# A change to a kernel

A Trainium2 kernel in raw Bass. Each change is traced through the code before it is run; then its result is given, and at the end why.

## The inputs

From the reference program:

~~~python
kernel_name = 'mk_adaln_d1_jaxref_r4_ea7bb2'
~~~

The reference program's inputs, by name, type and shape:

~~~text
L0_attn_X: float32 [2, 2048, 1024]
L0_attn_Wq: float32 [1024, 1024]
L0_attn_Wk: float32 [1024, 256]
L0_attn_Wv: float32 [1024, 256]
L0_attn_Wo: float32 [1024, 1024]
L0_ffn_W: float32 [1024, 1024]
L0_ffn_b: float32 [1024]
L0_ffn_A: float32 [64, 1024]
L0_ffn_B: float32 [1024, 64]
L0_ffn_gate_w: float32 [4, 1024]
L0_ffn_gate_b: float32 [4]
L0_c: float32 [2, 1024]
L0_wmod: float32 [1024, 6144]
~~~

## The kernel

This version passes the check below. Parts that the changes do not touch are left out, as marked.

~~~python
from contextlib import ExitStack
import numpy as np
import concourse.bass as bass
from concourse import mybir
F32 = mybir.dt.float32
F32R = mybir.dt.float32r
BF16 = mybir.dt.bfloat16
ALU = mybir.AluOpType
ACT = mybir.ActivationFunctionType
AX = mybir.AxisListType
P = 128
B, T, C = 2, 2048, 1024
H, HKV, D = 32, 8, 32
G = H // HKV
KB = C // P
CH = 512
NCH = T // CH
TT = CH // P
NT = T // P
KV = HKV * D
NG = B * HKV
RANKS = (8, 16, 32, 64)
RMAX = RANKS[-1]
NR = len(RANKS)
XW = RMAX + NR
EPS = 1e-5
MASKED = -1e30
SCALE = float(D) ** -0.5
SWAP = [(i + D // 2) % D for i in range(D)]
MOD_COLS = 256
PIECE = KB * MOD_COLS
MOD_BLKS = MOD_COLS // P
def wait_alone(eng, sem, value, met):
    if not isinstance(value, int):
        value = eng.to_reg(value)
    eng.wait_ge(*met)
    eng.wait_ge(sem, value)
def f32(ap):
    return ap.bitcast(F32)
def rows(ap, k=KB):
    return ap.rearrange("(k p) n -> p k n", p=P)
def project(nc, io, scratch, mod):
    QS, KS, VS, GATES = scratch["q"], scratch["k"], scratch["v"], scratch["gates"]
    NSTAGE = 3
    first_mod = 2 * C // MOD_COLS
    in_loop = (6 * C // MOD_COLS - first_mod) // (B * NCH)
    QB, KVB = C // P, KV // P
    UNITS = QB + KVB + TT
    RU = QB + KVB
    V_ORDER = (2, 3, 0, 1)
    LN_AFTER = 5
    with ExitStack() as ctx:
        def sb(name, shape, dt=F32):
            return ctx.enter_context(nc.sbuf_tensor(name, shape, dt))
        def sem(name):
            return ctx.enter_context(nc.semaphore(name))
        stage = sb("stage", [P, NSTAGE, PIECE])
        wq = sb("wq", [P, 2, KB, C], F32R)
        wk = sb("wk", [P, 2, KB, KV], F32R)
        wv = sb("wv", [P, 2, KB, KV], F32R)
        ident = sb("ident_f", [P, P])
        c_t = sb("c_t", [P, KB, B])
        e_c = sb("e_c", [P, KB, B])
        silu = sb("silu", [P, KB, B])
        x = sb("x", [P, TT, C])
        stats = sb("stats", [P, TT, 2, 6])
        mv = sb("mv", [P, TT, 2])
        var = sb("var", [P, TT])
        rstd = sb("rstd", [P, TT])
        minus_half = sb("minus_half", [P, TT])
# ... lines 71 to 75 left out
        xcos = sb("xcos", [P, CH])
        q = sb("q", [P, 2, CH])
        qhl = sb("qhl", [P, 2, 2, CH], F32R)
        vt = sb("vt", [P, 2, KV])
        acc = ctx.enter_context(nc.psum_tensor("acc", [P, 4, CH], F32))
        tp = ctx.enter_context(nc.psum_tensor("tp", [P, 2, CH], F32))
        mod_ps = ctx.enter_context(nc.psum_tensor("mod_ps", [P, CH], F32))
        consts_in = sem("consts_in")
        stage_in = [sem(f"stage_in{b}") for b in range(NSTAGE)]
        whi_done = sem("whi_done")
        wlo_done = sem("wlo_done")
        c_exp = sem("c_exp")
        silu_done = sem("silu_done")
        mod_mm = sem("mod_mm")
        mod_out = sem("mod_out")
        mod_final = sem("mod_final")
        gates_out = sem("gates_out")
        x_in = sem("x_in")
        rope_in = sem("rope_in")
        var_done = sem("var_done")
        rstd_done = sem("rstd_done")
        xhat_done = sem("xhat_done")
        tp_done = sem("tp_done")
# ... lines 99 to 101 left out
        acc_free = sem("acc_free")
        v_step = sem("v_step")
        q_done = sem("q_done")
        q_hi = sem("q_hi")
        q_lo = sem("q_lo")
        q_stored = [sem(f"q_stored{b}") for b in range(2)]
        v_stored = [sem(f"v_stored{b}") for b in range(2)]
        dve_step = sem("dve_step")
        ident_zero = sem("ident_zero")
        ident_done = sem("ident_done")
        wmod = rows(io["wmod"])
        pieces = [(wmod[:, :, m * MOD_COLS:(m + 1) * MOD_COLS], None) for m in range(first_mod)]
        kq = PIECE // C
        for k0 in range(0, KB, kq):
            pieces.append((rows(io["wq"])[:, k0:k0 + kq, :], (wq, k0, kq)))
        pieces.append((rows(io["wk"]), (wk, 0, KB)))
        pieces.append((rows(io["wv"]), (wv, 0, KB)))
        NP = len(pieces)
        NW = NP - first_mod
        def uses(b, before=NP):
            return len(range(b, before, NSTAGE))
        def staged(pi):
            b = pi % NSTAGE
            return stage[:, b, :], b, uses(b, pi) + 1
        def chunks(eng, body):
            with eng.Fori(0, B * NCH - 1) as n:
                body(n, False)
            body(B * NCH - 1, True)
        with nc.Block() as block:
            @block.sync
            def _(sp):
                sp.dma_start(c_t[:, :, :], io["cT"].rearrange("(k p) b -> p k b", p=P)).then_inc(consts_in, 16)
                for s in (*q_stored, *v_stored):
                    sp.sem_inc(s, 16)
                def load_x(n):
                    sp.dma_start(x[:, :, :], io["x"][bass.ds(n * CH, CH), :].rearrange("(a p) c -> p a c", p=P)).then_inc(x_in, 16)
                load_x(0)
                for pi, (src, _) in enumerate(pieces):
                    buf, b, n = staged(pi)
                    if pi >= NSTAGE:
                        before = pi - NSTAGE
                        if before < first_mod:
                            sp.wait_ge(mod_mm, before + 1)
                        else:
                            sp.wait_ge(wlo_done, before - first_mod + 1)
                    sp.dma_start(buf.rearrange("p (k n) -> p k n", n=src.shape[-1]), src).then_inc(stage_in[b], 16)
                sp.wait_ge(wlo_done, NW)
                def chunk(n, last):
                    bi, j = n // NCH, n % NCH
                    def wait(semaphore, value):
                        wait_alone(sp, semaphore, value, (wlo_done, NW))
                    wait(q_done, n * RU + 1)
                    sp.dma_start(rope[:, :, :], io["rope"][:, :, bass.ds(n * CH, CH)]).then_inc(rope_in, 16)
                    if not last:
                        wait(tp_done, n * KB + (KB + 1))
                        load_x(n + 1)
                    for u in range(in_loop):
                        wait(mod_mm, n * in_loop + (first_mod - in_loop + u + 1))
                        sp.dma_start(stage[:, u, :].rearrange("p (k n) -> p k n", n=MOD_COLS),
                                     wmod[:, :, bass.ds((n * in_loop + (first_mod + u)) * MOD_COLS, MOD_COLS)]).then_inc(stage_in[u], 16)
                    for m in range(RU):
                        wait(q_lo, n * RU + (m + 3))
                        if m < QB:
                            dst = QS[:, bass.ds(bi * C + m * P, P), bass.ds(j * CH, CH)]
                        else:
                            dst = KS[:, bass.ds(bi * KV + (m - QB) * P, P), bass.ds(j * CH, CH)]
                        sp.dma_start(dst.rearrange("s r t -> r s t"), f32(qhl[:, m % 2, :, :])).then_inc(q_stored[m % 2], 16)
                    for i, a in enumerate(V_ORDER):
                        wait(acc_free, n * UNITS + (RU + i + 5))
                        sp.dma_start(VS[bass.ds(bi * HKV, HKV), :, bass.ds(j * TT + a, 1), :].rearrange("g p a d -> p g (a d)"),
                                     vt[:, a % 2, :].rearrange("p (g d) -> p g d", d=D)).then_inc(v_stored[a % 2], 16)
                chunks(sp, chunk)
                sp.wait_ge(mod_final, 3)
                for gi, first in enumerate((2 * KB, 5 * KB)):
                    for b in range(B):
                        sp.dma_start(GATES[b, gi, :].rearrange("(k p) -> p k", p=P),
                                     mod[:, first:first + KB, b], allow_slow_non_contiguous=True).then_inc(gates_out, 16)
                sp.wait_ge(gates_out, 16 * 2 * B)
                for s in q_stored:
                    sp.wait_ge(s, 16 * (B * NCH * RU // 2 + 1))
                for s in v_stored:
                    sp.wait_ge(s, 16 * (B * NCH * TT // 2 + 1))
            @block.gpsimd
            def _(pool):
                nc.gpsimd.memset(ident[:, :], 0.0).then_inc(ident_zero, 1)
                nc.gpsimd.memset(minus_half[:, :], -0.5).then_inc(ident_zero, 1)
                pool.wait_ge(ident_zero, 2)
                nc.gpsimd.affine_select(out=ident[:, :], in_=ident[:, :], compare_op=ALU.not_equal, fill=1.0,
                                        base=0, pattern=[[-1, P]], channel_multiplier=1).then_inc(ident_done, 1)
                pool.sem_inc(q_lo, 2)
                def root(n):
                    pool.wait_ge(var_done, n + 1)
                    nc.gpsimd.tensor_tensor(rstd[:, :], var[:, :], minus_half[:, :], ALU.pow).then_inc(rstd_done, 1)
                def chunk(n, last):
                    for m in range(RU):
                        if m == LN_AFTER and not last:
                            root(n + 1)
                        pool.wait_ge(q_hi, n * RU + (m + 1))
                        pool.wait_ge(q_stored[m % 2], (n * (RU // 2) + (m // 2 + 1)) * 16)
                        nc.gpsimd.tensor_tensor(qhl[:, m % 2, 1, :], q[:, m % 2, :], f32(qhl[:, m % 2, 0, :]),
                                                ALU.subtract).then_inc(q_lo, 1)
                root(0)
                chunks(pool, chunk)
            @block.scalar
            def _(act):
                act.wait_ge(consts_in, 16)
                nc.scalar.activation(e_c[:, :, :], c_t[:, :, :], ACT.Exp, scale=-1.0).then_inc(c_exp, 1)
                for pi, (src, w) in enumerate(pieces):
                    if w:
                        buf, b, cnt = staged(pi)
                        act.wait_ge(stage_in[b], 16 * cnt)
                        nc.scalar.activation(w[0][:, 0, w[1]:w[1] + w[2], :], buf.rearrange("p (k n) -> p k n", n=src.shape[-1]),
                                             ACT.Copy).then_inc(whi_done, 1)
                def modulate(n):
                    for k in range(KB):
                        if k >= 2:
                            act.wait_ge(h_lo, n * KB + (k - 1))
                        if not isinstance(n, int):
                            if k < KB - 1:
                                act.wait_ge(v_step, n * (KB - 1) + (k + 2 - KB))
                            else:
                                act.wait_ge(acc_done, n * UNITS)
                        wait_alone(act, tp_done, n * KB + (k + 2), (mod_out, first_mod))
                        shift, scale = (mod[:, v * KB + k, bass.ds(n // NCH, 1)] for v in (0, 1))
                        nc.scalar.activation(hf[:, k % 2, :], tp[:, k % 2, :], ACT.Identity, bias=shift, scale=scale)
                        nc.scalar.activation(hT[:, 0, k, :], tp[:, k % 2, :], ACT.Identity, bias=shift, scale=scale).then_inc(h_hi, 1)
                def chunk(n, last):
                    for m in range(RU):
                        act.wait_ge(q_done, n * RU + (m + 2))
                        act.wait_ge(q_stored[m % 2], (n * (RU // 2) + (m // 2 + 1)) * 16)
                        nc.scalar.activation(qhl[:, m % 2, 0, :], q[:, m % 2, :], ACT.Copy).then_inc(q_hi, 1)
                    if not last:
                        modulate(n + 1)
                modulate(0)
                chunks(act, chunk)
            @block.vector
            def _(dve):
                dve.sem_inc(acc_free, 4)
                dve.sem_inc(q_done, 1)
                dve.wait_ge(c_exp, 1)
                nc.vector.tensor_scalar(e_c[:, :, :], e_c[:, :, :], 1.0, None, ALU.add).then_inc(dve_step, 1)
                dve.wait_ge(dve_step, 1)
                nc.vector.reciprocal(silu[:, :, :], e_c[:, :, :]).then_inc(dve_step, 1)
                dve.wait_ge(dve_step, 2)
                nc.vector.tensor_tensor(silu[:, :, :], silu[:, :, :], c_t[:, :, :], ALU.mult).then_inc(silu_done, 1)
                for pi in range(first_mod):
                    dve.wait_ge(mod_mm, pi + 1)
                    src = mod_ps[:, 0:MOD_BLKS * B].rearrange("p (m b) -> p m b", b=B)
                    dst = mod[:, pi * MOD_BLKS:(pi + 1) * MOD_BLKS, :]
                    one = 1.0 if pi * MOD_COLS >= C else 0.0
                    nc.vector.tensor_scalar(dst, src, one, None, ALU.add).then_inc(mod_out, 1)
                wn = 0
                for pi, (src, w) in enumerate(pieces):
                    if w:
                        wn += 1
                        buf, b, _ = staged(pi)
                        v = buf.rearrange("p (k n) -> p k n", n=src.shape[-1])
                        dve.wait_ge(whi_done, wn)
                        nc.vector.tensor_tensor(w[0][:, 1, w[1]:w[1] + w[2], :], v, f32(w[0][:, 0, w[1]:w[1] + w[2], :]),
                                                ALU.subtract).then_inc(wlo_done, 1)
                STEPS = 2 + 2 * RU
                def norm(n, base, step):
                    dve.wait_ge(x_in, n * 16 + 16)
                    for a in range(TT):
                        for half in range(2):
                            ins = nc.vector.bn_stats(stats[:, a, half, :], x[:, a, half * CH:(half + 1) * CH])
                    ins.then_inc(dve_step, 1)
                    wait_alone(dve, dve_step, base + (step + 1), (silu_done, 1))
                    for a in range(TT):
                        ins = nc.vector.bn_aggr(mv[:, a, :], stats[:, a, :, :].rearrange("p h s -> p (h s)"))
                    ins.then_inc(dve_step, 1)
                    dve.wait_ge(dve_step, base + (step + 2))
                    nc.vector.tensor_scalar(var[:, :], mv[:, :, 1], EPS, None, ALU.add).then_inc(var_done, 1)
                    dve.wait_ge(rstd_done, n + 1)
                    for a in range(TT):
                        nc.vector.tensor_scalar(x[:, a, :], x[:, a, :], mv[:, a, 0:1], rstd[:, a:a + 1],
                                                ALU.subtract, ALU.mult).then_inc(xhat_done, 1)
                def low_parts(n, blocks):
                    for k in blocks:
                        dve.wait_ge(h_hi, n * KB + (k + 1))
                        nc.vector.tensor_tensor(hT[:, 1, k, :], hf[:, k % 2, :], f32(hT[:, 0, k, :]), ALU.subtract).then_inc(h_lo, 1)
                def chunk(n, last):
                    base, step = n * STEPS, 4
                    dve.wait_ge(rope_in, n * 16 + 16)
                    for m in range(RU):
                        if m == LN_AFTER and not last:
                            norm(n + 1, base, step)
                            step += 2
                        summed = n * RU + (m + 1)
                        if not isinstance(n, int):
                            summed = dve.to_reg(summed)
                        wait_alone(dve, acc_done, n * UNITS + (m + 1), (silu_done, 1))
                        dve.wait_ge(q_done, summed)
                        nc.vector.stream_shuffle(swp[:, :], acc[:, m % 4, :], SWAP).then_inc(dve_step, 1)
                        nc.vector.tensor_tensor(xcos[:, :], acc[:, m % 4, :], rope[:, 0, :], ALU.mult).then_inc(acc_free, 1)
                        step += 1
                        dve.wait_ge(dve_step, base + step)
                        nc.vector.tensor_tensor(xsin[:, :], swp[:, :], rope[:, 1, :], ALU.mult).then_inc(dve_step, 1)
                        step += 1
                        dve.wait_ge(dve_step, base + step)
                        dve.wait_ge(acc_free, n * UNITS + (m + 5))
                        dve.wait_ge(q_lo, n * RU + (m + 1))
                        nc.vector.tensor_tensor(q[:, m % 2, :], xcos[:, :], xsin[:, :], ALU.add).then_inc(q_done, 1)
                    for u in range(in_loop):
                        dve.wait_ge(mod_mm, n * in_loop + (first_mod + u + 1))
                        src = mod_ps[:, 0:MOD_BLKS * B].rearrange("p (m b) -> p m b", b=B)
                        nc.vector.tensor_copy(mod[:, bass.ds((n * in_loop + (first_mod + u)) * MOD_BLKS, MOD_BLKS), :], src).then_inc(mod_out, 1)
                    if not last:
                        low_parts(n + 1, range(KB - 2))
                    for i, a in enumerate(V_ORDER):
                        dve.wait_ge(acc_done, n * UNITS + (RU + i + 1))
                        dve.wait_ge(v_stored[a % 2], (n * (TT // 2) + (i // 2 + 1)) * 16)
                        nc.vector.tensor_copy(vt[:, a % 2, :], acc[:, (RU + a) % 4, 0:KV]).then_inc(acc_free, 1)
                    if not last:
                        low_parts(n + 1, range(KB - 2, KB))
                norm(0, 0, 2)
                low_parts(0, range(KB))
                chunks(dve, chunk)
                dve.wait_ge(mod_out, 6 * C // MOD_COLS)
                step = B * NCH * STEPS + 2
                for first in (2 * KB, 5 * KB):
                    g = mod[:, first:first + KB, :]
                    nc.vector.tensor_scalar(e_c[:, :, :], g, 0.0, 2.0, ALU.is_ge, ALU.mult).then_inc(dve_step, 1)
                    nc.vector.scalar_tensor_tensor(out=c_t[:, :, :], in0=g, scalar=-1.0, in1=g, op0=ALU.mult, op1=ALU.max).then_inc(dve_step, 1)
                    step += 2
                    dve.wait_ge(dve_step, step)
                    nc.vector.tensor_scalar(c_t[:, :, :], c_t[:, :, :], 0.25, None, ALU.max).then_inc(dve_step, 1)
                    step += 1
                    dve.wait_ge(dve_step, step)
                    nc.vector.scalar_tensor_tensor(out=g, in0=e_c[:, :, :], scalar=-1.0, in1=c_t[:, :, :],
                                                   op0=ALU.add, op1=ALU.mult).then_inc(mod_final, 1)
                    dve.wait_ge(mod_final, 1)
                s2 = mod[:, 4 * KB:5 * KB, :]
                nc.vector.tensor_scalar(s2, s2, 1.0, None, ALU.add).then_inc(mod_final, 1)
            @block.tensor
            def _(pe):
                def mod_piece(buf, b, landed, done):
                    pe.wait_ge(stage_in[b], landed)
                    if not isinstance(done, int) or done:
                        pe.wait_ge(mod_out, done)
                    w = buf.rearrange("p (k n) -> p k n", n=MOD_COLS)
                    for m in range(MOD_BLKS):
                        for k in range(KB):
                            ins = nc.tensor.matmul(mod_ps[:, m * B:(m + 1) * B], w[:, k, m * P:(m + 1) * P], silu[:, k, :],
                                                   start=k == 0, stop=k == KB - 1)
                    ins.then_inc(mod_mm, 1)
                pe.sem_inc(tp_done, 1)
                pe.wait_ge(silu_done, 1)
                pe.wait_ge(ident_done, 1)
                for pi in range(first_mod):
                    buf, b, cnt = staged(pi)
                    mod_piece(buf, b, 16 * cnt, pi)
                def turn(n, k):
                    if k >= 2:
                        pe.wait_ge(h_hi, n * KB + (k - 1))
                    for a in range(TT):
                        if k == 0:
                            pe.wait_ge(xhat_done, n * TT + (a + 1))
                        ins = nc.tensor.transpose(tp[:, k % 2, a * P:(a + 1) * P], x[:, a, k * P:(k + 1) * P], ident[:, :])
                    ins.then_inc(tp_done, 1)
                def chunk(n, last):
                    for m in range(RU):
                        w, c0 = (wq, m * P) if m < QB else (wk, (m - QB) * P)
                        pe.wait_ge(acc_free, n * UNITS + (m + 1))
                        for k in range(KB):
                            if m == 0:
                                pe.wait_ge(h_lo, n * KB + (k + 1))
                            for ws, hs in ((0, 0), (0, 1), (1, 0)):
                                ins = nc.tensor.matmul(acc[:, m % 4, :], w[:, ws, k, c0:c0 + P], hT[:, hs, k, :],
                                                       start=(k, ws, hs) == (0, 0, 0), stop=(k, ws) == (KB - 1, 1))
                        ins.then_inc(acc_done, 1)
                    for u in range(in_loop):
                        mod_piece(stage[:, u, :], u, n * 16 + 16 * (uses(u) + 1), n * in_loop + (first_mod + u))
                    for k in range(KB):
                        for i, a in enumerate(V_ORDER):
                            if k == 0:
                                pe.wait_ge(acc_free, n * UNITS + (RU + i + 1))
                            for hs, ws in ((0, 0), (0, 1), (1, 0)):
                                ins = nc.tensor.matmul(acc[:, (RU + a) % 4, 0:KV], hT[:, hs, k, a * P:(a + 1) * P], wv[:, ws, k, :],
                                                       start=(k, ws, hs) == (0, 0, 0), stop=(k, hs) == (KB - 1, 1))
                            if k == KB - 1:
                                ins.then_inc(acc_done, 1)
                        if k < KB - 1:
                            ins.then_inc(v_step, 1)
                        if not last:
                            turn(n + 1, k)
                for k in range(KB):
                    turn(0, k)
                pe.wait_ge(wlo_done, NW)
                chunks(pe, chunk)
LEAD = 18
MAX_PER_STEP = G
STEPS = [(j, k) for j in range(NCH) for k in range(TT * (j + 1))]
NS = len(STEPS)
MAXIMA = [(j, r, s, h) for j in range(NCH) for r in range(TT) for s in range(j + 1) for h in range(G)]
NM = len(MAXIMA)
assert NM == MAX_PER_STEP * NS
PAIRS = [s for s, (j, k) in enumerate(STEPS) if j and k % 2 == 0 and k < TT * j + 2]
PAIR_OF = {s + i: q for q, s in enumerate(PAIRS) for i in range(2)}
PAIR_PRODUCT = [s + 3 for s in PAIRS]
NPAIR = len(PAIRS)
def first_column(s):
    j, k = STEPS[s]
    return max(k - TT * j, 0) * P
def first_step(j):
    return sum(TT * (i + 1) for i in range(j))
# ... lines 408 to 426 left out
def attend(nc, io, scratch):
    QS, KS, VS, OS = (scratch[k] for k in ("q", "k", "v", "o"))
    PB = 8
    PIECES = 4
    PW = CH // PIECES
    with ExitStack() as ctx:
        def sb(name, shape, dt=F32):
            return ctx.enter_context(nc.sbuf_tensor(name, shape, dt))
        def sem(name):
            return ctx.enter_context(nc.semaphore(name))
# ... lines 437 to 454 left out
        s_max = ctx.enter_context(nc.psum_tensor("s_max", [P, G, CH], F32))
        s_exp = ctx.enter_context(nc.psum_tensor("s_exp", [P, 2, CH], F32))
        o_ps = ctx.enter_context(nc.psum_tensor("o_ps", [P, CH], F32))
        den_ps = ctx.enter_context(nc.psum_tensor("den_ps", [P, CH], F32))
# ... lines 459 to 480 left out
        NLOAD = 7
# ... lines 482 to 487 left out
        with nc.Block() as block:
            @block.sync
            def _(sp):
                def load(g, par):
                    for row, part in ((0, 0), (1, 1), (2, 0)):
                        sp.dma_start(f32(qst[par][row * D:(row + 1) * D, :, :]),
                                     QS[part, bass.ds(g * P, P), :].rearrange("(h d) t -> d h t", d=D)).then_inc(loaded[par], 16)
                    for row, part in ((0, 0), (1, 0), (2, 1)):
                        sp.dma_start(f32(kst[par][row * D:(row + 1) * D, :]), KS[part, bass.ds(g * D, D), :]).then_inc(loaded[par], 16)
                    sp.dma_start(v[par][:, :, :], VS[bass.ds(g, 1), :, :, :].rearrange("g p a d -> p (g a) d")).then_inc(loaded[par], 16)
                def body(g, par, last):
                    for j in range(NCH):
                        if j == NCH - 1 and not isinstance(g, int):
                            wait_alone(sp, pv_done, g * NS + (NS + PB), (const_set, 4))
                            load(g + 2, par)
                        wait_alone(sp, o_lo, g * NCH + (j + 3), (const_set, 4))
                        sp.dma_start(OS[:, bass.ds(g * P, P), j * CH:(j + 1) * CH].rearrange("s r t -> r s t"),
                                     f32(ohl[:, j % 2, :, :])).then_inc(o_stored[j % 2], 16)
                for i, s in enumerate(o_stored):
                    sp.sem_inc(s, 16 * (i + 1))
                for par in range(2):
                    load(par, par)
                group_pairs(sp, body)
                for i, s in enumerate(o_stored):
                    sp.wait_ge(s, 16 * (NG * NCH // 2 + i + 1))
            @block.gpsimd
            def _(pool):
                for t, fill in ((ident[:, :], 0.0), (ident_b[:, :], 0.0), (mask_q[:, :], 0.0), (mask_k[:, :], 0.0)):
                    nc.gpsimd.memset(t, fill).then_inc(const_set, 1)
                nc.gpsimd.memset(ones[:, :], 1.0).then_inc(const_done, 1)
                nc.gpsimd.memset(f32(shift2[:, :, :]), 0.0).then_inc(const_done, 1)
                pool.wait_ge(const_set, 4)
                for t in (ident, ident_b):
                    nc.gpsimd.affine_select(out=t[:, :], in_=t[:, :], compare_op=ALU.not_equal, fill=1.0,
                                            base=0, pattern=[[-1, P]], channel_multiplier=1).then_inc(const_done, 1)
                nc.gpsimd.affine_select(out=mask_q[:, :], in_=mask_q[:, :], compare_op=ALU.is_ge, fill=MASKED,
                                        base=0, pattern=[[-1, P]], channel_multiplier=1).then_inc(const_done, 1)
                nc.gpsimd.affine_select(out=mask_k[:, :], in_=mask_k[:, :], compare_op=ALU.is_ge, fill=MASKED,
                                        base=0, pattern=[[1, P]], channel_multiplier=-1).then_inc(const_done, 1)
                def add_pair(g, q):
                    s, b = PAIRS[q], q % 2
                    c0 = first_column(s + 1)
                    pool.wait_ge(exp_done, g * (G * NS) + (G * (s + 2) + 2))
                    pool.wait_ge(pv_done, g * NS + (PAIR_PRODUCT[q - 2] - (0 if q >= 2 else NS) + 1 + PB))
                    nc.gpsimd.tensor_tensor(pair_sum[:, b, :, c0:CH], probs[:, s % PB, :, c0:CH], probs[:, (s + 1) % PB, :, c0:CH],
                                            ALU.add).then_inc(pair_done, 1)
                def output(g, j):
                    n, b = g * NCH + j, (j + 1) % 2
                    pool.wait_ge(rden_done, n + 2)
                    pool.wait_ge(o_read, n + 2)
                    pool.wait_ge(o_lo, n + 1)
                    nc.gpsimd.tensor_tensor(o[:, :], o_raw[:, :], rden[:, :], ALU.mult).then_inc(o_done, 1)
                    wait_alone(pool, o_done, n + 2, (const_set, 4))
                    wait_alone(pool, o_stored[b], (g * (NCH // 2) + (j // 2 + 1)) * 16, (const_set, 4))
                    nc.gpsimd.tensor_copy(ohl[:, b, 0, :], o[:, :]).then_inc(o_hi, 1)
                    pool.wait_ge(o_hi, n + 1)
                    nc.gpsimd.tensor_tensor(ohl[:, b, 1, :], o[:, :], f32(ohl[:, b, 0, :]), ALU.subtract).then_inc(o_lo, 1)
                def body(g, par, last):
                    for j in range(NCH):
                        if j == 0:
                            output(g, j)
                        for q, s in enumerate(PAIRS):
                            if STEPS[s][0] == j:
                                add_pair(g, q)
                                if STEPS[s][1] == TT:
                                    output(g, j)
                for done in (rden_done, o_read, o_lo, o_done, den_read):
                    pool.sem_inc(done, 1)
                pool.sem_inc(pair_done, PB // 2)
                group_pairs(pool, body)
                output(NG, 0)
            def turned_shift(eng_copy, eng, done, g, par, j, heads):
                eng.wait_ge(shift_turned, g * NCH + (j + 1))
                for h in heads:
                    ins = eng_copy(qst[par][3 * D:3 * D + 2, h, j * CH:(j + 1) * CH], s_max[h * D:h * D + 2, G - 1, :])
                ins.then_inc(done, 1)
            @block.scalar
            def _(act):
                def copy(dst, src):
                    return nc.scalar.activation(dst, src, ACT.Copy)
                def read_den(g, j):
                    act.wait_ge(pv_done, g * NS + (first_step(j) + PB))
                    act.wait_ge(rden_done, g * NCH + (j + 1))
                    nc.scalar.activation(den[:, :], den_ps[:, :], ACT.Copy).then_inc(den_read, 1)
                def body(g, par, last):
                    for s, (j, k) in enumerate(STEPS):
                        c0 = first_column(s)
                        _, due = step_plan(s, last)
                        for h in range(G):
                            act.wait_ge(exp_scores, g * (G * NS) + (G * s + h + 1))
                            if h == 0:
                                act.wait_ge(pv_done, g * NS + (s + 1))
                                q = PAIR_OF.get((s - PB) % NS)
                                if q is not None:
                                    act.wait_ge(pair_done, g * NPAIR + (q + 1 + PB // 2 - (0 if s >= PB else NPAIR)))
                            nc.scalar.activation(probs[:, s % PB, h, c0:CH], s_exp[:, h % 2, c0:CH], ACT.Exp,
                                                 scale=SCALE).then_inc(exp_done, 1)
                            if h == 1 and due:
                                turned_shift(copy, act, shift_in_act, g + due[0], (par + due[0]) % 2, due[1], (0, 1))
                        if k == 0:
                            read_den(g, j)
                act.sem_inc(exp_done, 2)
                for t in range(1, LEAD):
                    if due := shift_due(0, t):
                        turned_shift(copy, act, shift_in_act, 0, 0, due[1], (0, 1))
                group_pairs(act, body)
                read_den(NG, 0)
# ... lines 595 to 613 left out
                def copy(dst, src):
                    return nc.vector.tensor_copy(dst, src)
# ... lines 616 to 674 left out
                def shift_read(g, j):
                    pe.wait_ge(shift_in_act, g * NCH + (j + 1))
                    pe.wait_ge(shift_in_dve, g * NCH + (j + 1))
# ... lines 678 to 760 left out
def feed(nc, io, scratch, mod, out):
    OS, GATES = scratch["o"], scratch["gates"]
    NSTAGE = 3
    with ExitStack() as ctx:
        def sb(name, shape, dt=F32):
            return ctx.enter_context(nc.sbuf_tensor(name, shape, dt))
        def psum(name, shape):
            return ctx.enter_context(nc.psum_tensor(name, shape, F32))
        def sem(name):
            return ctx.enter_context(nc.semaphore(name))
# ... lines 771 to 803 left out
        stage_in = [sem(f"fstage_in{b}") for b in range(NSTAGE)]
# ... lines 805 to 807 left out
        whi_done = sem("fwhi_done")
        wlo_done = sem("fwlo_done")
# ... lines 810 to 818 left out
        tp_done = sem("ftp_done")
# ... lines 820 to 834 left out
        pieces = [(rows(io["wo"])[:, k, :], wo[:, :, k, :]) for k in range(KB)]
        pieces += [(rows(io["wT"])[:, k, :], w[:, :, k, 0:C]) for k in range(KB)]
        NP = len(pieces) + 1
# ... lines 838 to 854 left out
        def is_last(n):
            return isinstance(n, int) and n == NT - 1
        def is_first(n):
            return isinstance(n, int) and n == 0
        with nc.Block() as block:
# ... lines 860 to 877 left out
                def load_x(b, n, par):
                    sp.dma_start(x[par][:, :], io["x"][bass.ds(b * T + n * P, P), :]).then_inc(x_in[par], 16)
# ... lines 880 to 900 left out
            def _(pool):
                nc.gpsimd.memset(ident[:, :], 0.0).then_inc(ident_zero, 1)
                nc.gpsimd.memset(minus_half[:, :], -0.5).then_inc(ident_zero, 1)
                nc.gpsimd.memset(zm[:, RMAX:RMAX + 1], 1.0).then_inc(consts_done, 1)
                pool.wait_ge(ident_zero, 2)
                nc.gpsimd.affine_select(out=ident[:, :], in_=ident[:, :], compare_op=ALU.not_equal, fill=1.0,
                                        base=0, pattern=[[-1, P]], channel_multiplier=1).then_inc(consts_done, 1)
                with pool.Fori(0, B * NT) as n:
                    pool.wait_ge(var_done, n + 1)
                    nc.gpsimd.tensor_tensor(rstd[:, :], var[:, :], minus_half[:, :], ALU.pow).then_inc(rstd_done, 1)
            @block.scalar
            def _(act):
                for i, (src, hi, _, b, cnt) in enumerate(split_pieces()):
                    if i < NP - 1:
                        act.wait_ge(stage_in[b], 16 * cnt)
                    else:
                        act.wait_ge(consts_in, 16 * 5)
                    nc.scalar.activation(hi, src, ACT.Copy).then_inc(whi_done, 1)
                with act.Fori(0, B) as b:
                    def affine(n):
                        if not is_first(n):
                            act.wait_ge(main_done, b * NT + n)
                        wait_alone(act, tp_done, b * NT + (n + 1), (whi_done, NP))
                        for k in range(KB):
                            shift, scale = (mod[:, v * KB + k, bass.ds(b, 1)] for v in (3, 4))
                            ins = nc.scalar.activation(hf[:, k * P:(k + 1) * P], tp[:, k // TT, (k % TT) * P:(k % TT + 1) * P],
                                                       ACT.Identity, bias=shift, scale=scale)
                        ins.then_inc(hf_done, 1)
                        act.wait_ge(hf_done, b * NT + (n + 1))
                        nc.scalar.activation(hT[:, 0, :, :], hf.rearrange("p (k t) -> p k t", t=P), ACT.Copy).then_inc(h_hi, 1)
                    def body(n, par):
                        act.wait_ge(lg_done, b * NT + (n + 1))
                        nc.scalar.activation(e[:, :], lg[:, :], ACT.Exp, bias=nmax[:, :], accum_out=esum[:, :]).then_inc(e_done, 1)
                        act.wait_ge(ztp_done, b * NT + (n + 1))
                        nc.scalar.activation(zt[:, :], ztp[0:RMAX + 1, 0:P], ACT.Copy).then_inc(zt_done, 1)
                        if not is_last(n):
                            affine(n + 1)
                    affine(0)
                    tiles(act, body)
            @block.vector
            def _(dve):
# ... lines 942 to 946 left out
                with dve.Fori(0, B) as b:
                    dve.wait_ge(gates_in, b * 32 + 32)
                    XS = 4
                    def norm(n, par):
                        def step(ins, i):
                            ins.then_inc(step_x, 1)
                            dve.wait_ge(step_x, (b * NT + n) * XS + (i + 1))
                        dve.wait_ge(y1_done, b * NT + (n + 1))
                        if not is_first(n):
                            dve.wait_ge(tp_done, b * NT + n)
                        dve.wait_ge(x_in[par], (b * NT + n - par) * 8 + 16)
                        step(nc.vector.tensor_tensor(xh, y1[:, :, :].rearrange("p h c -> p (h c)"), gates[:, 0, :], ALU.mult), 0)
                        step(nc.vector.tensor_tensor(x[par][:, :], x[par][:, :], xh, ALU.add), 1)
                        for half in range(2):
                            ins = nc.vector.bn_stats(stats[:, half, :], x[par][:, half * CH:(half + 1) * CH])
                        ins.then_inc(step_x, 1)
                        wait_alone(dve, step_x, (b * NT + n) * XS + 3, (wlo_done, NP))
                        step(nc.vector.bn_aggr(mv[:, :], stats[:, :, :].rearrange("p h s -> p (h s)")), 3)
                        nc.vector.tensor_scalar(var[:, :], mv[:, 1:2], EPS, None, ALU.add).then_inc(var_done, 1)
                        dve.wait_ge(rstd_done, b * NT + (n + 1))
                        nc.vector.tensor_scalar(xh, x[par][:, :], mv[:, 0:1], rstd[:, :], ALU.subtract, ALU.mult).then_inc(xhat_done, 1)
# ... lines 968 to 971 left out
                    ZS = 7
# ... lines 973 to 1025 left out
                    def turn(n):
                        pe.wait_ge(xhat_done, b * NT + (n + 1))
                        if not is_first(n):
                            pe.wait_ge(hf_done, b * NT + n)
                        for k in range(KB):
                            ins = nc.tensor.transpose(tp[:, k // TT, (k % TT) * P:(k % TT + 1) * P], xh[:, k * P:(k + 1) * P], ident[:, :])
                        ins.then_inc(tp_done, 1)
# ... lines 1033 to 1067 left out
def build(nc, io, out):
    with ExitStack() as ctx:
        scratch = {
            "q": nc.dram_tensor("q_scratch", (2, B * C, T), F32, kind="Internal").ap(),
            "k": nc.dram_tensor("k_scratch", (2, B * KV, T), F32, kind="Internal").ap(),
            "v": nc.dram_tensor("v_scratch", (NG, P, NT, D), F32, kind="Internal").ap(),
            "o": nc.dram_tensor("o_scratch", (2, B * C, T), F32, kind="Internal").ap(),
            "gates": nc.dram_tensor("gates_scratch", (B, 2, C), F32, kind="Internal").ap(),
        }
        mod = ctx.enter_context(nc.sbuf_tensor("mod", [P, 6 * KB, B], F32))
# ... lines 1078 to 1080 left out
def rope_table():
# ... lines 1082 to 1086 left out
    return np.ascontiguousarray(np.tile(head, (P // D, 1, B)).astype(np.float32))
def kernel(L0_attn_X, L0_attn_Wq, L0_attn_Wk, L0_attn_Wv, L0_attn_Wo, L0_ffn_W, L0_ffn_b, L0_ffn_A, L0_ffn_B,
# ... lines 1089 to 1099 left out
    io = {k: nc.dram_tensor(f"in_{k}", a.shape, mybir.dt.from_np(a.dtype), kind="ExternalInput").ap() for k, a in arrays.items()}
    out = nc.dram_tensor("out", (B * T, C), F32, kind="ExternalOutput").ap()
# ... lines 1102 to 1105 left out
~~~

## The check

Each version is built for the chip and then run in the instruction-level simulator with its race detector on. The run must end, and the outputs must be finite and agree with the reference within bounds. A version can fail by a data race, a semaphore race, a deadlock, NaN or inf, wrong values, a read of memory that it has not written, or a refusal by the build. The simulator fills memory that was never written with NaN and refuses most reads of bytes that still belong to an earlier tile.

## Change 1, to the kernel above

~~~diff
--- before.py
+++ after.py
@@ -61,7 +61,9 @@
         ident = sb("ident_f", [P, P])
         c_t = sb("c_t", [P, KB, B])
         e_c = sb("e_c", [P, KB, B])
-        silu = sb("silu", [P, KB, B])
+        silu = sb("silu", [P, KB, D])
+        pick = sb("pick", [P, B])
+        mod_row = sb("mod_row", [P, 2, MOD_COLS])
         x = sb("x", [P, TT, C])
         stats = sb("stats", [P, TT, 2, 6])
         mv = sb("mv", [P, TT, 2])
@@ -79,14 +81,18 @@
         vt = sb("vt", [P, 2, KV])
         acc = ctx.enter_context(nc.psum_tensor("acc", [P, 4, CH], F32))
         tp = ctx.enter_context(nc.psum_tensor("tp", [P, 2, CH], F32))
-        mod_ps = ctx.enter_context(nc.psum_tensor("mod_ps", [P, CH], F32))
+        mod_ps = ctx.enter_context(nc.psum_tensor("mod_ps", [P, MOD_COLS], F32))
+        mod_col = ctx.enter_context(nc.psum_tensor("mod_col", [P, MOD_BLKS, B], F32))
         consts_in = sem("consts_in")
         stage_in = [sem(f"stage_in{b}") for b in range(NSTAGE)]
         whi_done = sem("whi_done")
         wlo_done = sem("wlo_done")
         c_exp = sem("c_exp")
         silu_done = sem("silu_done")
+        silu_zero = sem("silu_zero")
         mod_mm = sem("mod_mm")
+        mod_row_out = sem("mod_row_out")
+        mod_turned = sem("mod_turned")
         mod_out = sem("mod_out")
         mod_final = sem("mod_final")
         gates_out = sem("gates_out")
@@ -108,6 +114,7 @@
         v_stored = [sem(f"v_stored{b}") for b in range(2)]
         dve_step = sem("dve_step")
         ident_zero = sem("ident_zero")
+        pick_step = sem("pick_step")
         ident_done = sem("ident_done")
         wmod = rows(io["wmod"])
         pieces = [(wmod[:, :, m * MOD_COLS:(m + 1) * MOD_COLS], None) for m in range(first_mod)]
@@ -185,6 +192,12 @@
             def _(pool):
                 nc.gpsimd.memset(ident[:, :], 0.0).then_inc(ident_zero, 1)
                 nc.gpsimd.memset(minus_half[:, :], -0.5).then_inc(ident_zero, 1)
+                nc.gpsimd.memset(silu[:, :, :], 0.0).then_inc(silu_zero, 1)
+                nc.gpsimd.memset(pick[:, :], 0.0).then_inc(pick_step, 1)
+                for c in range(P // D):
+                    pool.wait_ge(pick_step, c + 1)
+                    nc.gpsimd.affine_select(out=pick[:, :], in_=pick[:, :], compare_op=ALU.not_equal, fill=1.0,
+                                            base=-c * D, pattern=[[-1, B]], channel_multiplier=1).then_inc(pick_step, 1)
                 pool.wait_ge(ident_zero, 2)
                 nc.gpsimd.affine_select(out=ident[:, :], in_=ident[:, :], compare_op=ALU.not_equal, fill=1.0,
                                         base=0, pattern=[[-1, P]], channel_multiplier=1).then_inc(ident_done, 1)
@@ -206,12 +219,6 @@
             def _(act):
                 act.wait_ge(consts_in, 16)
                 nc.scalar.activation(e_c[:, :, :], c_t[:, :, :], ACT.Exp, scale=-1.0).then_inc(c_exp, 1)
-                for pi, (src, w) in enumerate(pieces):
-                    if w:
-                        buf, b, cnt = staged(pi)
-                        act.wait_ge(stage_in[b], 16 * cnt)
-                        nc.scalar.activation(w[0][:, 0, w[1]:w[1] + w[2], :], buf.rearrange("p (k n) -> p k n", n=src.shape[-1]),
-                                             ACT.Copy).then_inc(whi_done, 1)
                 def modulate(n):
                     for k in range(KB):
                         if k >= 2:
@@ -233,6 +240,12 @@
                     if not last:
                         modulate(n + 1)
                 modulate(0)
+                for pi, (src, w) in enumerate(pieces):
+                    if w:
+                        buf, b, cnt = staged(pi)
+                        act.wait_ge(stage_in[b], 16 * cnt)
+                        nc.scalar.activation(w[0][:, 0, w[1]:w[1] + w[2], :], buf.rearrange("p (k n) -> p k n", n=src.shape[-1]),
+                                             ACT.Copy).then_inc(whi_done, 1)
                 chunks(act, chunk)
             @block.vector
             def _(dve):
@@ -241,24 +254,15 @@
                 dve.wait_ge(c_exp, 1)
                 nc.vector.tensor_scalar(e_c[:, :, :], e_c[:, :, :], 1.0, None, ALU.add).then_inc(dve_step, 1)
                 dve.wait_ge(dve_step, 1)
-                nc.vector.reciprocal(silu[:, :, :], e_c[:, :, :]).then_inc(dve_step, 1)
+                nc.vector.reciprocal(e_c[:, :, :], e_c[:, :, :]).then_inc(dve_step, 1)
                 dve.wait_ge(dve_step, 2)
-                nc.vector.tensor_tensor(silu[:, :, :], silu[:, :, :], c_t[:, :, :], ALU.mult).then_inc(silu_done, 1)
-                for pi in range(first_mod):
-                    dve.wait_ge(mod_mm, pi + 1)
-                    src = mod_ps[:, 0:MOD_BLKS * B].rearrange("p (m b) -> p m b", b=B)
-                    dst = mod[:, pi * MOD_BLKS:(pi + 1) * MOD_BLKS, :]
-                    one = 1.0 if pi * MOD_COLS >= C else 0.0
-                    nc.vector.tensor_scalar(dst, src, one, None, ALU.add).then_inc(mod_out, 1)
-                wn = 0
-                for pi, (src, w) in enumerate(pieces):
-                    if w:
-                        wn += 1
-                        buf, b, _ = staged(pi)
-                        v = buf.rearrange("p (k n) -> p k n", n=src.shape[-1])
-                        dve.wait_ge(whi_done, wn)
-                        nc.vector.tensor_tensor(w[0][:, 1, w[1]:w[1] + w[2], :], v, f32(w[0][:, 0, w[1]:w[1] + w[2], :]),
-                                                ALU.subtract).then_inc(wlo_done, 1)
+                dve.wait_ge(silu_zero, 1)
+                nc.vector.tensor_tensor(silu[:, :, 0:B], e_c[:, :, :], c_t[:, :, :], ALU.mult).then_inc(silu_done, 1)
+                def read_mod_row(u, piece):
+                    dve.wait_ge(mod_mm, piece + 1)
+                    if not isinstance(piece, int) or piece >= 2:
+                        dve.wait_ge(mod_turned, piece - 1)
+                    nc.vector.tensor_copy(mod_row[:, u, :], mod_ps[:, :]).then_inc(mod_row_out, 1)
                 STEPS = 2 + 2 * RU
                 def norm(n, base, step):
                     dve.wait_ge(x_in, n * 16 + 16)
@@ -284,6 +288,8 @@
                     base, step = n * STEPS, 4
                     dve.wait_ge(rope_in, n * 16 + 16)
                     for m in range(RU):
+                        if m == RU - 1:
+                            read_mod_row(0, n * in_loop + first_mod)
                         if m == LN_AFTER and not last:
                             norm(n + 1, base, step)
                             step += 2
@@ -302,10 +308,11 @@
                         dve.wait_ge(acc_free, n * UNITS + (m + 5))
                         dve.wait_ge(q_lo, n * RU + (m + 1))
                         nc.vector.tensor_tensor(q[:, m % 2, :], xcos[:, :], xsin[:, :], ALU.add).then_inc(q_done, 1)
+                    read_mod_row(1, n * in_loop + (first_mod + 1))
                     for u in range(in_loop):
-                        dve.wait_ge(mod_mm, n * in_loop + (first_mod + u + 1))
-                        src = mod_ps[:, 0:MOD_BLKS * B].rearrange("p (m b) -> p m b", b=B)
-                        nc.vector.tensor_copy(mod[:, bass.ds((n * in_loop + (first_mod + u)) * MOD_BLKS, MOD_BLKS), :], src).then_inc(mod_out, 1)
+                        dve.wait_ge(mod_turned, n * in_loop + (first_mod + u + 1))
+                        nc.vector.tensor_copy(mod[:, bass.ds((n * in_loop + (first_mod + u)) * MOD_BLKS, MOD_BLKS), :],
+                                              mod_col[:, :, :]).then_inc(mod_out, 1)
                     if not last:
                         low_parts(n + 1, range(KB - 2))
                     for i, a in enumerate(V_ORDER):
@@ -315,7 +322,24 @@
                     if not last:
                         low_parts(n + 1, range(KB - 2, KB))
                 norm(0, 0, 2)
+                for pi in range(first_mod + 1):
+                    if pi < first_mod:
+                        read_mod_row(pi % 2, pi)
+                    if pi:
+                        dve.wait_ge(mod_turned, pi)
+                        one = 1.0 if (pi - 1) * MOD_COLS >= C else 0.0
+                        nc.vector.tensor_scalar(mod[:, (pi - 1) * MOD_BLKS:pi * MOD_BLKS, :], mod_col[:, :, :],
+                                                one, None, ALU.add).then_inc(mod_out, 1)
                 low_parts(0, range(KB))
+                wn = 0
+                for pi, (src, w) in enumerate(pieces):
+                    if w:
+                        wn += 1
+                        buf, b, _ = staged(pi)
+                        v = buf.rearrange("p (k n) -> p k n", n=src.shape[-1])
+                        dve.wait_ge(whi_done, wn)
+                        nc.vector.tensor_tensor(w[0][:, 1, w[1]:w[1] + w[2], :], v, f32(w[0][:, 0, w[1]:w[1] + w[2], :]),
+                                                ALU.subtract).then_inc(wlo_done, 1)
                 chunks(dve, chunk)
                 dve.wait_ge(mod_out, 6 * C // MOD_COLS)
                 step = B * NCH * STEPS + 2
@@ -335,22 +359,33 @@
                 nc.vector.tensor_scalar(s2, s2, 1.0, None, ALU.add).then_inc(mod_final, 1)
             @block.tensor
             def _(pe):
-                def mod_piece(buf, b, landed, done):
+                def mod_rows(buf, b, landed, piece):
                     pe.wait_ge(stage_in[b], landed)
-                    if not isinstance(done, int) or done:
-                        pe.wait_ge(mod_out, done)
+                    if not isinstance(piece, int) or piece:
+                        pe.wait_ge(mod_row_out, piece)
                     w = buf.rearrange("p (k n) -> p k n", n=MOD_COLS)
+                    for k in range(KB):
+                        c = k % 4 * D
+                        ins = nc.tensor.matmul(mod_ps[c:c + D, :], silu[:, k, :], w[:, k, :], start=k < 4, stop=k >= KB - 4)
+                    ins.then_inc(mod_mm, 1)
+                def mod_turn(u, piece):
+                    pe.wait_ge(mod_row_out, piece + 1)
+                    if not isinstance(piece, int) or piece:
+                        pe.wait_ge(mod_out, piece)
                     for m in range(MOD_BLKS):
-                        for k in range(KB):
-                            ins = nc.tensor.matmul(mod_ps[:, m * B:(m + 1) * B], w[:, k, m * P:(m + 1) * P], silu[:, k, :],
-                                                   start=k == 0, stop=k == KB - 1)
-                    ins.then_inc(mod_mm, 1)
-                pe.sem_inc(tp_done, 1)
+                        ins = nc.tensor.matmul(mod_col[:, m, :], mod_row[:, u, m * P:(m + 1) * P], pick[:, :], start=True, stop=True)
+                    ins.then_inc(mod_turned, 1)
                 pe.wait_ge(silu_done, 1)
                 pe.wait_ge(ident_done, 1)
-                for pi in range(first_mod):
-                    buf, b, cnt = staged(pi)
-                    mod_piece(buf, b, 16 * cnt, pi)
+                pe.wait_ge(pick_step, P // D + 1)
+                for pi in range(first_mod + 1):
+                    if pi < first_mod:
+                        buf, b, cnt = staged(pi)
+                        mod_rows(buf, b, 16 * cnt, pi)
+                    if pi:
+                        mod_turn((pi - 1) % 2, pi - 1)
+                def in_rows(n, u):
+                    mod_rows(stage[:, u, :], u, n * 16 + 16 * (uses(u) + 1), n * in_loop + (first_mod + u))
                 def turn(n, k):
                     if k >= 2:
                         pe.wait_ge(h_hi, n * KB + (k - 1))
@@ -362,6 +397,10 @@
                 def chunk(n, last):
                     for m in range(RU):
                         w, c0 = (wq, m * P) if m < QB else (wk, (m - QB) * P)
+                        if m in (0, QB):
+                            pe.wait_ge(wlo_done, NW - 2 if m == 0 else NW - 1)
+                        if m == RU - 1:
+                            in_rows(n, 0)
                         pe.wait_ge(acc_free, n * UNITS + (m + 1))
                         for k in range(KB):
                             if m == 0:
@@ -370,8 +409,8 @@
                                 ins = nc.tensor.matmul(acc[:, m % 4, :], w[:, ws, k, c0:c0 + P], hT[:, hs, k, :],
                                                        start=(k, ws, hs) == (0, 0, 0), stop=(k, ws) == (KB - 1, 1))
                         ins.then_inc(acc_done, 1)
-                    for u in range(in_loop):
-                        mod_piece(stage[:, u, :], u, n * 16 + 16 * (uses(u) + 1), n * in_loop + (first_mod + u))
+                    in_rows(n, 1)
+                    pe.wait_ge(wlo_done, NW)
                     for k in range(KB):
                         for i, a in enumerate(V_ORDER):
                             if k == 0:
@@ -383,11 +422,12 @@
                                 ins.then_inc(acc_done, 1)
                         if k < KB - 1:
                             ins.then_inc(v_step, 1)
+                        if k < in_loop:
+                            mod_turn(k, n * in_loop + (first_mod + k))
                         if not last:
                             turn(n + 1, k)
                 for k in range(KB):
                     turn(0, k)
-                pe.wait_ge(wlo_done, NW)
                 chunks(pe, chunk)
 LEAD = 18
 MAX_PER_STEP = G
~~~

### Trace

1. Hunks in order, without judgement.
 - Buffers: `silu` grows to [P, 8, 32]. `pick` [P, 2] and `mod_row` [P, 2, 256] are new.
 - PSUM: `mod_ps` becomes [P, 256], `mod_col` [P, 2, 2] is new. New semaphores are `silu_zero`, `mod_row_out`, `mod_turned`, `pick_step`.
 - gpsimd: memsets of `silu` and `pick`, then four `affine_select` on `pick`.
 - scalar: the high-part weight copies move from before `modulate(0)` to after it.
 - vector: the reciprocal goes in place in `e_c`. The `silu` product writes columns 0:B. `read_mod_row` is new. The first-pieces loop and the low-part weight loop move behind `norm(0, 0, 2)`. In the chunk, `read_mod_row(0, ...)` comes at m == RU - 1 and `read_mod_row(1, ...)` after the units.
 - tensor: `mod_piece` is replaced by `mod_rows` and `mod_turn`. The line `pe.sem_inc(tp_done, 1)` is removed. The `wlo_done` wait before the chunks becomes waits inside them.

2. Constants: KB = 8, B = 2, NCH = 4, TT = 4, QB = 8, KVB = 2, RU = 10, UNITS = 14, first_mod = 2048/256 = 8, in_loop = (24 - 8)/8 = 2. kq = 2048/1024 = 2 gives four wq pieces, plus wk and wv, so NW = 6.

3. `pick`: is it complete before the PE reads it? The memset makes `pick_step` 1. For c = 0..3 the wait is c + 1 and each select increments, ending at 5. The fill goes where p - 32c - i = 0, so rows 32c + i hold 1 in column i. The PE waits `pick_step` for P // D + 1 = 5. Closed. `ident_done` is still incremented after these on Pool.

4. `silu`: Pool zeroes all 32 columns and increments `silu_zero`. Vector does `dve.wait_ge(silu_zero, 1)` before writing 0:B and incrementing `silu_done`, and the PE waits `silu_done`. Both writes are ordered before the read. The in-place reciprocal sits between `dve_step` waits 1 and 2, and the product comes after wait 2. The count before `norm(0, 0, 2)` is still 2.

5. Matmul shapes in `mod_rows`: stationary `silu[:, k, :]` is 128x32, moving `w[:, k, :]` is 128x256, output `mod_ps[c:c + D, :]` with c = 0, 32, 64, 96. For k = 0..3, start=True once in each quadrant. For k = 4..7 the same quadrants accumulate. Does the start at k = 1 clear the bits of quadrant 0? The Trainium skill's PSUM page states that the zero region is the bank times the quadrants written, so quadrant 0 keeps its bits. Then `mod_turn` computes sum over p of `mod_row[p, col] * pick[p, b]`, which adds rows b, 32+b, 64+b, 96+b, each holding two k blocks. The sum over all eight k is complete, and the other rows are zeros.

6. Preamble pieces. PE: rows(0); rows(1) waits `mod_row_out` 1; turn(0) waits `mod_row_out` 1; rows(2) waits 2; turn(1) waits `mod_row_out` 2 and `mod_out` 1. Vector: read 0; read 1, then the `mod_turned` 1 wait and the write of `mod` blocks 0:2; read 2 waits `mod_turned` 1. The last trip, pi = 8, turns piece 7 after `mod_out` 7, and Vector brings `mod_out` to 8. The offset `one` uses (pi - 1) * 256 >= 1024, so pieces 4..7 get 1.0, as before. No circular wait here.

7. PSUM placement: acc takes 4 banks and tp 2. `mod_ps` is now 1 KiB and `mod_col` 16 bytes. If both shared one bank, `mod_turn(0)` could write while Vector reads `mod_ps` for piece 1. Whether two raw PSUM tensors are packed into one bank is not shown by the printed lines. It stays open and carries little weight.

8. The removed increment. Waits on this `tp_done`: scalar has `wait_alone(act, tp_done, n * KB + (k + 2), ...)` and sync has `wait(tp_done, n * KB + (KB + 1))`. Before the change the count was 1 at the start, and turn(0, k) brought it to k + 2, matching exactly. Now the count starts at 0 and turn(0, k) brings it to k + 1. Is the increment re-added anywhere? No added line names `tp_done`. In `project`, the left-out stretches 71-75 and 99-101 stand among buffer and semaphore declarations. The only printed increment left in `project` is `ins.then_inc(tp_done, 1)` in `turn`.

9. Walk the first pass of turns. turn(0, 0) and turn(0, 1) need no `h_hi`, so `tp_done` = 2. modulate(0) k = 0 waits 2 and passes, giving `h_hi` = 1. turn(0, 2) waits `h_hi` 1, giving 3, and modulate k = 1 waits 3 and passes.
 In the middle, modulate k = 4 waits 6 (turn 5), which lets turn(0, 6) pass on `h_hi` 5. modulate k = 5 waits 7 and gives `h_hi` 6. turn(0, 7) waits 6 and gives `tp_done` = 8. modulate k = 6 waits 8 and gives `h_hi` 7.
 The last, k = 7, waits 0 + 9 = 9, while the PE has issued only eight transposes' increments.

10. Can a ninth increment arrive? It is turn(1, 0), in the PE's chunk 0, behind the ten units and the first V pass. At m = 0 the PE first executes `pe.wait_ge(wlo_done, NW - 2 ...)`, that is 4. `wlo_done` comes from Vector after `low_parts(0, range(KB))`, whose k = 7 waits `h_hi` 8. `h_hi` 8 is the activation behind the `tp_done` 9 wait. In addition `wlo_done` needs `whi_done`, which Scalar now issues only after `modulate(0)` returns. So Scalar waits for PE, PE for Vector, and Vector for Scalar. Even without the weight wait, the m = 0 unit would wait `h_lo` 8, which needs `h_hi` 8 too.

11. Could sync or Pool break the cycle? Sync stages pieces and then waits `wlo_done` for reuse of a stage buffer. Pool waits `q_hi`. Neither increments `tp_done`. The cycle holds on every schedule.

12. Remaining places. In the chunk, `in_rows(n, 0)` waits `mod_row_out` 2n + 8, supplied by the preamble or the former chunk. `read_mod_row(0, ...)` stands before Vector's last unit, and PE issues the rows before that unit, so they meet. The `wlo_done` waits 4, 5 and 6 match wq, wk and wv. These would hold if reached.

13. Weighing: the bank question in step 7 depends on unseen allocation. The missing initial `tp_done` increment stops Scalar at modulate(0), k = 7, on every schedule, and nothing later can release it. The forecast is a hang in the first phase.

Verdict before the run: it deadlocks (chance of passing: 2 in 100).

### Result

The version deadlocked.

~~~text
DeadlockException: Deadlock detected!
simulate(): machine quiescent with 20 timeline(s) still parked — deadlock:
  core 0 I-16036: parked on SemWait { wait: SyncWait { sync_type: semaphore, id: 127, ant_name: Some("q_hi"), wait_mode: sem_ge_reg, wait_value: None, wait_reg: Some("Pool_tmp_430") }, receive_overhead_ns: 8 }
  core 0 I-16070: parked on SemWait { wait: SyncWait { sync_type: semaphore, id: 105, ant_name: Some("wlo_done"), wait_mode: sem_ge_imm, wait_value: Some(4), wait_reg: None }, receive_overhead_ns: 12 }
  core 0 I-578: parked on SemWait { wait: SyncWait { sync_type: semaphore, id: 120, ant_name: Some("tp_done"), wait_mode: sem_ge_imm, wait_value: Some(9), wait_reg: None }, receive_overhead_ns: 8 }
  core 0 I-78: parked on SemWait { wait: SyncWait { sync_type: semaphore, id: 105, ant_name: Some("wlo_done"), wait_mode: sem_ge_imm, wait_value: Some(1), wait_reg: None }, receive_overhead_ns: 0 }
[cut]
~~~

## Trying a fix

Steps 8 to 10 found it. I-578 waits for `tp_done` 9, `modulate(0)` at k = 7, but removing `pe.sem_inc(tp_done, 1)` leaves eight increments. I-16070 (`wlo_done` 4), I-78 (`wlo_done` 1) and I-16036 (`q_hi`) follow. Restoring the seed serves both readers; the list is cut.

~~~diff
--- before.py
+++ after.py
@@ -376,4 +376,5 @@
                         ins = nc.tensor.matmul(mod_col[:, m, :], mod_row[:, u, m * P:(m + 1) * P], pick[:, :], start=True, stop=True)
                     ins.then_inc(mod_turned, 1)
+                pe.sem_inc(tp_done, 1)
                 pe.wait_ge(silu_done, 1)
                 pe.wait_ge(ident_done, 1)
~~~

The seed makes `tp_done` k + 2 after `turn(0, k)`, so the wait for 9 is met, `h_hi` reaches 8 and the weight splits can start. Sync's wait for n * KB + 9 again means all eight transposes of chunk n. The in-loop counts of `mod_mm`, `mod_row_out`, `mod_turned` and `mod_out` close on recount. The remaining risks are the PSUM placement of `mod_col` and a fault in code that the hang kept from running; both weigh little. Chance of passing: 88 in 100.

The patched version stopped with an error in the simulator.

~~~text
RuntimeError: Attempt to read from psum tensor acc but that data is in the middle of an accumulation group. 
~~~

### A second try, on top of the first

The first fault is gone; one it hid now shows: a Vector read of `acc` meets an open group. `V_ORDER` starts with a = 2, 3, so the V pass opens banks 0, 1, 2, 3. Banks 0 and 1 still hold units 8 and 9, which need `acc_free` 14n + 13 and 14n + 14; the waits ask for 11 and 12. Before the change `mod_piece` for u = 1 waited for a `mod_out` that Vector raised after all ten units. Now `in_rows(n, 1)` waits only for the `mod_row_out` of `read_mod_row(0, ...)`, which Vector issues before unit 9. So the PE may open bank 1 while unit 9 is unread. Bank (RU + a) % 4 last held unit 6 + a, hence the wait must be RU + a + 1. Reordering `V_ORDER` would instead break the next chunk's `acc` waits.

~~~diff
--- before.py
+++ after.py
@@ -416,5 +416,5 @@
                         for i, a in enumerate(V_ORDER):
                             if k == 0:
-                                pe.wait_ge(acc_free, n * UNITS + (RU + i + 1))
+                                pe.wait_ge(acc_free, n * UNITS + (RU + a + 1))
                             for hs, ws in ((0, 0), (0, 1), (1, 0)):
                                 ins = nc.tensor.matmul(acc[:, (RU + a) % 4, 0:KV], hT[:, hs, k, a * P:(a + 1) * P], wv[:, ws, k, :],
~~~

The four waits become 13, 14, 11 and 12 above 14n, so each bank's last unit is read before V overwrites it. Vector reaches 14 from its ten units alone, with no V product needed, so no cycle arises. The next chunk's waits still match the V reads of banks 0 to 3 in order. A further ordering once lent by `mod_out` could be missing; `hT`, `tp`, `x`, `mod_row` and `stage` keep their own waits on recount. Chance of passing: 88 in 100.

The patched version passed the check.

The run confirms both fixes together, in the simulator only, as the patched version was not run on a chip. The `acc_free` patch cures the second fault. Of its four waits, only the one for a = 3 adds needed order; it gives up starting bank 1 before unit 9 is read. The second try's "waits only for the `mod_row_out`" is too narrow: `mod_rows` also waits for `stage_in`, which does not order the read of unit 9 in the same chunk.

## Why change 1 failed

The first rule is counting in the code: a wait above every reachable increment never passes. Before the change the initial `pe.sem_inc(tp_done, 1)` supplied the one count that `turn` does not. A chip would hang too; the Trainium skill's page on debugging hangs names unsatisfiable semaphore waits as a cause.

The second rule concerns reuse of a PSUM bank. A wait protects a bank only if the count that it asks for includes the increment of the last read of that bank, or one that comes only after that read, whatever the position in the issue order. The V pass takes its banks by `a`, while its waits counted by `i`, so they were too low for banks 0 and 1 even in the kernel before the change. The `mod_out` wait of the second in-loop piece covered for them, because Vector raised it behind the reads of all ten units.

In the failing version bank 0 was still covered: Vector raises the `mod_row_out` that `in_rows(n, 1)` awaits behind its read of unit 8. Bank 1 was not. The hang kept this code from running, so the first run could not show it.

The trace in hindsight. The forecast of a deadlock was right, and steps 8 to 10 decided it. No second fault was foreseen. Step 12 checked the waits that the change wrote, but not the order that the old `mod_piece` had lent to the unchanged `acc_free` waits of the V pass; its closing words hold for the `wlo_done` counts and do not reach `acc`. Step 7 was left open on PSUM packing; the patched version keeps the same two PSUM tensors and passed the simulator's check. Step 8 leaned lightly on the left-out declarations; the parked wait confirms that no other increment arrived.

To carry over. When a change removes an initial `sem_inc`, recount every wait on that semaphore on all engines against the increments issued by then, and check whether moved work now sits between the waiter and the next increment. When it replaces or moves a wait, also recount the unchanged waits behind it: the old wait may have been what ordered a buffer's last read before its next write.
